# Residual block: group norm, two weight-quantised 3x3 convolutions, two batch norms

A Trainium2 kernel in raw Bass, and a series of changes to it. Each change is traced through the code, then its result is given.

Each of the sixteen image pairs fills the 128 partitions; 13 slots in `slots` hold them, and three pairs are spilled to DRAM by DMAs on the sync queue. In phase 0 the vector engine computes group-norm statistics, the scalar engine writes the high part `hi` and the vector engine the remainder `lo` into `split`, the tensor engine runs `conv` in four rounds per pair into three PSUM buffers, and `evacuate` on the scalar engine writes each round back over the slot. Phase 1 repeats this with the first batch norm and ReLU folded into `hi` and `lo`, and a last loop applies the second batch norm and adds the skip path. Batch statistics come from `bn_stats` on the vector engine and from accumulated sums on the scalar engine. Counting semaphores such as `hi_ready`, `lo_ready`, `round_done`, `evacuated` and `bn_seen` order the engines.

## The inputs

The reference program's inputs, by name, type and shape:

~~~text
x: float32 [32, 64, 56, 56]
L0_conv_w1: float32 [64, 64, 3, 3]
L0_conv_b1: float32 [64]
L0_conv_gamma1: float32 [64]
L0_conv_beta1: float32 [64]
L0_conv_w2: float32 [64, 64, 3, 3]
L0_conv_b2: float32 [64]
L0_conv_gamma2: float32 [64]
L0_conv_beta2: float32 [64]
~~~

## The kernel

This version passes the check below. Parts that the changes do not touch are left out, as marked.

~~~python
from contextlib import ExitStack
import concourse.bass as bass
from concourse import mybir
F32 = mybir.dt.float32
F16 = mybir.dt.float16
BF16 = mybir.dt.bfloat16
U32 = mybir.dt.uint32
ALU = mybir.AluOpType
ACT = mybir.ActivationFunctionType
AX = mybir.AxisListType
P = 128
GN_EPS = 1e-5
BN_EPS = 1e-5
QMAX = 127.0
ROUND = 12582912.0
GN_SCALE = 512.0
GN_GAIN = GN_SCALE * 2.0 ** 0.5
BN_SCALE = 64.0
def conv_block_kernel(nc, x, w1, b1, g1, be1, w2, b2, g2, be2, out):
    NIMG, C, H, W = x.shape
    assert C == 64 and H == 56 and W == 56 and NIMG == 32
    NP = NIMG // 2
    PIX = H * W
    J = H // 2
    KB = J + 1
    AREA = 2 * KB * W
    RB = 7
    CH = RB * W
    NQ = J // RB
    NT = C * 9
    RES = 13
    SPILL = NP - RES
    LEAD = 2
    NJ = 2
    NPC = 4
    BUF = (0, 1, 2, 1)
    GN_CHUNK = 8 * W
    NGN = PIX // GN_CHUNK
# ... lines 39 to 42 left out
    ACT_MADE = [(t, j) for t in range(3) for j in range(1, 4)]
    SUMMED = {(t, q) for t in range(4, 13) for q in (0, 2, 3)} | {(13, 0), (13, 2), (14, 0), (14, 2),
                                                                 (15, 0), (15, 1), (15, 2)}
    BN_PLAN = {4: [(0, 0)], 5: [(0, 1), (4, 1)], 6: [(0, 2), (0, 3), (5, 1)], 7: [(1, 0), (6, 1)],
# ... lines 47 to 49 left out
    BN_ORDER = [[r for t in sorted(BN_PLAN) for r in BN_PLAN[t]], [(t, q) for t in range(NP) for q in range(NQ)]]
    BN_GROUPS = ((16, 29, 30), (16, 32, 48, 63, 64))
    assert sorted([*SUMMED, *BN_ORDER[0]]) == BN_ORDER[1]
    SPILL_AT = (6, 8, 10)
    with ExitStack() as ctx:
        def sb(name, shape, dt):
            return ctx.enter_context(nc.sbuf_tensor(name, shape, dt))
        def psum(name, shape, dt):
            return ctx.enter_context(nc.psum_tensor(name, shape, dt))
        def sem(name):
            return ctx.enter_context(nc.semaphore(name))
        y1_spill = nc.dram_tensor("y1_spill", [SPILL, P, AREA], F32, kind="Internal").ap()
        y2_spill = nc.dram_tensor("y2_spill", [SPILL, P, PIX], F32, kind="Internal").ap()
# ... lines 63 to 65 left out
        used = 0
        def part(n):
            nonlocal used
            used += n
            assert used <= AREA
            return xa[:, used - n:used]
        wraw = [part(NT)[0:C], part(NT)[0:C]]
        wq = [part(NT // 2).bitcast(BF16)[0:C].rearrange("o (t i) -> o t i", t=9) for _ in range(2)]
        identf = part(C)[0:C]
        identb = part(C // 2).bitcast(BF16)[0:C]
        wabsb = part(P)[0:C]
        par_rows = part(P)[0:32]
        ones = part(P)
        idx = part(32)
        idxt = part(32)
        eye = part(32)
        neg_half = part(1)
        pos_round = part(1)[0:C]
        ysums = part(2 * len(SUMMED)).rearrange("p (k n) -> p k n", k=2)
        ytotal = part(2)
        squares = part(CH).bitcast(BF16).rearrange("p (s m) -> p s m", s=2)
        neg_round = part(1)[0:C]
        wmat = [sb(f"wmat{n}", [P, 9, C], BF16) for n in (1, 2)]
        bn_avg = sb("bn_avg", [P, P], F32)
        par = sb("par", [P, 6], F32)
        wabs = sb("wabs", [P, 2], F32)
        wstat = sb("wstat", [P, 4], F32)
        qscale = sb("qscale", [P, 2], F32)
        evac_scale = sb("evac_scale", [P, 2], F32)
        pow2 = sb("pow2", [P, 2], F32)
        pabs = sb("pabs", [P, 2], F32)
        warm = sb("warm", [P, 1], F32)
        gn_tup = sb("gn_tup", [P, 2, NGN, 6], F32)
# ... lines 99 to 132 left out
        wmat_ready = sem("wmat_ready")
        evac_scale_ready = sem("evac_scale_ready")
        x0_loaded = [sem(f"x0_loaded{n}") for n in range(4)]
        x_loaded = [None, *[sem(f"x_loaded{t}") for t in range(1, NP)]]
# ... lines 137 to 140 left out
        gn_sd_ready = sem("gn_sd_ready")
        gn_chain = sem("gn_chain")
        gn_pool = sem("gn_pool")
        gn_scale_ready = sem("gn_scale_ready")
        gn_coef_ready = sem("gn_coef_ready")
        act_ready = sem("act_ready")
        direct_act = [sem(f"direct_act{n}") for n in (1, 2)]
        hi_ready = [sem(f"hi_ready{n}") for n in (1, 2)]
        lo_ready = [sem(f"lo_ready{n}") for n in (1, 2)]
        round_done = [sem(f"round_done{n}") for n in (1, 2)]
        evacuated = [sem(f"evacuated{n}") for n in (1, 2)]
        bn_seen = [sem(f"bn_seen{n}") for n in (1, 2)]
        half_taken = [sem(f"half_taken{n}") for n in (1, 2)]
        half_seen = [sem(f"half_seen{n}") for n in (1, 2)]
        bn_step = [sem(f"bn_step{n}") for n in (1, 2)]
        bn_sums = [sem(f"bn_sums{n}") for n in (1, 2)]
        bn_combined = [sem(f"bn_combined{n}") for n in (1, 2)]
        bn_chain = [sem(f"bn_chain{n}") for n in (1, 2)]
        bn_var_ready = [sem(f"bn_var_ready{n}") for n in (1, 2)]
        bn_sd_ready = [sem(f"bn_sd_ready{n}") for n in (1, 2)]
        bn_coef_ready = [sem(f"bn_coef_ready{n}") for n in (1, 2)]
        halo_done = sem("halo_done")
        y1_spilled = [sem(f"y1_spilled{n}") for n in range(SPILL)]
        y1_loaded = [sem(f"y1_loaded{n}") for n in range(SPILL)]
        y2_spilled = [sem(f"y2_spilled{n}") for n in range(SPILL)]
        y2_loaded = [sem(f"y2_loaded{n}") for n in range(SPILL)]
        skip_coef = sem("skip_coef")
        x3_loaded = [sem(f"x3_loaded{b}") for b in range(3)]
        u_ready = sem("u_ready")
        sum_ready = sem("sum_ready")
        out_ready = sem("out_ready")
        first_stored = [sem(f"first_stored{n}") for n in range(SPILL)]
        out_stored = sem("out_stored")
        A1, B1, A2 = bn_w[:, 0, 8:9], bn_w[:, 0, 9:10], bn_w[:, 1, 8:9]
        def pair_view(t, i):
            return t[2 * i:2 * i + 2].rearrange("n c h w -> (n c) (h w)")
        def piece(ap, ph, j):
            flat = lambda a: a.rearrange("p s r w -> p s (r w)")
            if ph == 0:
                v = ap[:, 0:2 * (J - 1) * W].rearrange("p (s r w) -> p s r w", s=2, w=W)
                first, stop = ((0, 9), (9, 16), (16, 23), (23, J - 1))[j]
                return [flat(v[:, :, first:stop])] + ([ap[:, 2 * (J - 1) * W:PIX]] if j == 3 else [])
            v = ap.rearrange("p (s r w) -> p s r w", s=2, w=W)
            first, stop = ((0, 10), (10, 17), (17, 24), (24, KB))[j]
            return [flat(v[:, :, first:stop])]
        def whole(ap, ph):
            return ap[:, 0:PIX] if ph == 0 else ap
        def slot_of(ph, t):
            return slots[:, (t % RES) if ph == 0 else SLOT2[t]]
        def hi_of(t):
            return split[:, t % 2, 0]
        def lo_of(t):
            return split[:, t % 2, 1]
        def round_rows(slot, ph, q):
            if ph == 0:
                v = slot.rearrange("p (s m) -> p s m", s=2)[:, :, W:]
            else:
                v = slot[:, 0:PIX].rearrange("p (s m) -> p s m", s=2)
            return v[:, :, q * CH:(q + 1) * CH]
        x3_buffers = [xa[:, 0:PIX]] + [
            split[:, k].rearrange("p h a -> p (h a)").bitcast(F32)[:, 0:PIX] for k in range(2)]
        spread_ps = stat_ps[:, 0:C]
        params_ps = wt_ps[:, NT:NT + 12].bitcast(F32)
        combined_ps = stat_ps[:, C + 8:C + 10]
        block = ctx.enter_context(nc.Block())
        @block.sync
        def _(sp):
            rows = 16 * W
            for n in range(4):
                stop = min(PIX, (n + 1) * rows)
                sp.dma_start(slots[:, 0, n * rows:stop], pair_view(x, 0)[:, n * rows:stop]).then_inc(x0_loaded[n], 16)
            for t in range(1, RES - 1):
                sp.dma_start(slots[:, t, 0:PIX], pair_view(x, t)).then_inc(x_loaded[t], 16)
            sp.wait_ge(lo_ready[0], NQ + 1)
            sp.dma_start(slots[:, RES - 1, 0:PIX], pair_view(x, RES - 1)).then_inc(x_loaded[RES - 1], 16)
            for t in range(NP):
                s = t % RES
                v = slots[:, s].rearrange("p (s r w) -> p s r w", s=2, w=W)
                sp.wait_ge(evacuated[0], NQ * (t + 1))
                if t >= 1:
                    sp.wait_ge(halo_done, 32 * t)
                sp.dma_start(v[C:P, :, 0, :], v[0:C, :, J, :]).then_inc(halo_done, 16)
                sp.dma_start(v[0:C, :, 0, :], v[C:P, :, 1, :]).then_inc(halo_done, 16)
                if t in SPILL_AT:
                    n = SPILL_AT.index(t)
                    sp.wait_ge(bn_seen[0], BN_ORDER[0].index((n, NQ - 1)) + 1)
                    sp.dma_start(y1_spill[n], slots[:, n]).then_inc(y1_spilled[n], 16)
                if t - 1 in SPILL_AT:
                    n = SPILL_AT.index(t - 1)
                    sp.wait_ge(y1_spilled[n], 16)
                    sp.dma_start(slots[:, n, 0:PIX], pair_view(x, RES + n)).then_inc(x_loaded[RES + n], 16)
            for t in range(SPILL):
                sp.wait_ge(evacuated[1], NQ * (t + 1))
                sp.dma_start(y2_spill[t], slots[:, SLOT2[t], 0:PIX]).then_inc(y2_spilled[t], 16)
                if t == 0:
                    sp.wait_ge(lo_ready[1], NQ)
                    sp.dma_start(x3_buffers[0], pair_view(x, PAIR3[0])).then_inc(x3_loaded[0], 16)
                sp.wait_ge(bn_seen[1], NQ * (t + 1))
                sp.wait_ge(y2_spilled[t], 16)
                sp.dma_start(slots[:, SLOT2[NP - SPILL + t]], y1_spill[t]).then_inc(y1_loaded[t], 16)
            sp.wait_ge(round_done[1], NQ * (NP - 1))
            sp.dma_start(x3_buffers[1], pair_view(x, PAIR3[1])).then_inc(x3_loaded[1], 16)
            sp.wait_ge(round_done[1], NQ * NP)
            sp.dma_start(x3_buffers[2], pair_view(x, PAIR3[2])).then_inc(x3_loaded[2], 16)
            for u in range(NP):
                dst, src = pair_view(out, PAIR3[u]), slots[:, SLOT3[u], 0:PIX]
                stored = first_stored[u] if u < SPILL else out_stored
                for k in range(4):
                    if u > 0 and k < 3:
                        continue
                    cols = slice(k * PIX // 4, (k + 1) * PIX // 4) if u == 0 else slice(0, PIX)
                    sp.wait_ge(out_ready, 4 * u + k + 1)
                    sp.dma_start(dst[:, cols], src[:, cols]).then_inc(stored, 16)
                if u + 3 < NP:
                    sp.dma_start(x3_buffers[u % 3], pair_view(x, PAIR3[u + 3])).then_inc(x3_loaded[u % 3], 16)
                if SPILL <= u < 2 * SPILL:
                    n = u - SPILL
                    sp.wait_ge(first_stored[n], 64 if n == 0 else 16)
                    sp.dma_start(slots[:, SLOT3[NP - SPILL + n], 0:PIX], y2_spill[n]).then_inc(y2_loaded[n], 16)
            sp.wait_ge(out_stored, 16 * (NP - SPILL))
        @block.gpsimd
        def _(pool):
            def evacuation_scale(n):
                pool.wait_ge(qscale_ready, n + 1)
                nc.gpsimd.tensor_scalar(evac_scale[:, n:n + 1], qscale[:, n:n + 1],
                                        1.0 / (GN_SCALE, BN_SCALE)[n], None, ALU.mult).then_inc(evac_scale_ready, 1)
                pool.wait_ge(evac_scale_ready, n + 1)
            nc.gpsimd.memset(identf, 0.0).then_inc(consts_set, 1)
            pool.wait_ge(consts_set, 1)
# ... lines 270 to 285 left out
            STEPS = 7
# ... lines 287 to 310 left out
        def _(sc):
            sc.dma_start(wraw[0], w1.rearrange("o i a b -> o (i a b)")).then_inc(weights_loaded[0], 16)
            for r, v in enumerate((b1, g1, be1, b2, g2, be2)):
                sc.dma_start(par_rows[r:r + 1].rearrange("r (h c) -> r h c", h=2),
                             v.rearrange("(r c) -> r c", r=1).unsqueeze(1).to_broadcast([1, 2, C])).then_inc(params_loaded, 16)
            sc.dma_start(wraw[1], w2.rearrange("o i a b -> o (i a b)")).then_inc(weights_loaded[1], 16)
            def affine(ph, t):
                if ph == 0:
                    return ACT.Identity, gn_b_all[:, t:t + 1], gn_s_all[:, t:t + 1]
                return ACT.Relu, B1, A1
            def wait_source(ph, t):
                if ph == 0:
                    sc.wait_ge(gn_coef_ready, t + 1)
                elif t >= NP - SPILL:
                    sc.wait_ge(y1_loaded[t - (NP - SPILL)], 16)
                else:
                    sc.wait_ge(halo_done, 32 * (PAIR2[t] + 1))
            def hi_whole(ph, t):
                func, bias, scale = affine(ph, t)
                wait_source(ph, t)
                nc.scalar.activation(whole(hi_of(t), ph), whole(slot_of(ph, t), ph), func, bias=bias,
                                     scale=scale).then_inc(hi_ready[ph], NQ)
            def hi_piece(ph, t, j):
                func, bias, scale = affine(ph, t)
                if j == 0:
                    wait_source(ph, t)
                for h, a in zip(piece(hi_of(t), ph, j), piece(slot_of(ph, t), ph, j)):
                    ins = nc.scalar.activation(h, a, func, bias=bias, scale=scale)
                ins.then_inc(hi_ready[ph], 1)
            def hi_and_act(t, j):
                hi_piece(0, t, j)
                func, bias, scale = affine(0, t)
                for a in piece(slot_of(0, t), 0, j):
                    ins = nc.scalar.activation(a, a, func, bias=bias, scale=scale)
                ins.then_inc(act_ready, 1)
            summed = 0
            summed_rounds = [NQ * t + q for t, q in sorted(SUMMED)]
            def evacuate(ph, t, q):
                nonlocal summed
                sc.wait_ge(round_done[ph], NQ * t + q + 1)
                if ph == 0 and t < NPC:
                    sc.wait_ge(lo_ready[0], NQ * t + min(q + 2, NQ))
                if ph == 1 and q == 0 and t < 2:
                    if t == 0:
                        sc.wait_ge(hi_ready[1], NQ)
                        sc.wait_ge(direct_act[1], NQ)
                    else:
                        sc.wait_ge(lo_ready[1], 2 * NQ)
                dst = round_rows(slot_of(ph, t), ph, q)
                src, bias, scale = conv_ps[:, BUF[q], :, 0:CH], par[:, 3 * ph:3 * ph + 1], evac_scale[:, ph:ph + 1]
                total = None
                if ph == 0 and (t, q) in SUMMED:
                    if summed:
                        sc.wait_ge(evacuated[0], summed_rounds[summed - 1] + 1)
                    nc.scalar.activation(squares, src, ACT.Square, bias=bias, scale=scale,
                                         accum_out=ysums[:, 1, summed:summed + 1])
                    total = ysums[:, 0, summed:summed + 1]
                    summed += 1
                if (t, q) == (NP - 1, NQ - 1):
                    nc.scalar.activation(dst[:, 1], src[:, 1], ACT.Identity, bias=bias, scale=scale).then_inc(half_taken[ph], 1)
                    sc.wait_ge(half_seen[ph], 1)
                    dst, src = dst[:, 0], src[:, 0]
                nc.scalar.activation(dst, src, ACT.Identity, bias=bias, scale=scale, accum_out=total).then_inc(evacuated[ph], 1)
            def weight_round(n):
                sc.wait_ge(inverse_ready, n + 1)
                nc.scalar.activation(wraw[n], wraw[n], ACT.Identity, bias=pos_round,
                                     scale=wstat[0:C, n + 2:n + 3]).then_inc(rounded, 1)
            def weight_quantise(n):
                sc.wait_ge(rounded, n + 1)
                nc.scalar.activation(wq[n], wraw[n].rearrange("o (i t) -> o t i", t=9), ACT.Identity,
                                     bias=neg_round).then_inc(quantised, 1)
            def gn_sqrt(t):
                sc.wait_ge(gn_var_ready, t + 1)
                nc.scalar.activation(gn_sd[:, :], gn_tmp[:, t % 2, 2:3], ACT.Sqrt).then_inc(gn_sd_ready, 1)
            sc.wait_ge(consts_set, 7)
            nc.scalar.activation(warm[:, :], ones[:, 0:1], ACT.Sqrt)
            sc.wait_ge(params_spread, 1)
            nc.scalar.copy(par[:, :], params_ps).then_inc(params_ready, 1)
            weight_round(0)
            gn_sqrt(0)
            weight_quantise(0)
            hi_piece(0, 0, 0)
            sc.wait_ge(params_ready, 1)
            sc.wait_ge(evac_scale_ready, 1)
            hi_and_act(0, 1)
            hi_and_act(0, 2)
# ... lines 397 to 438 left out
            def bn_sqrt(ph):
                sc.wait_ge(bn_var_ready[ph], 1)
                nc.scalar.activation(bn_sd[:, ph:ph + 1], bn_w[:, ph, 3:4], ACT.Sqrt, scale=-1.0).then_inc(bn_sd_ready[ph], 1)
            bn_sqrt(0)
            sc.wait_ge(bn_coef_ready[0], 1)
            sc.wait_ge(evac_scale_ready, 2)
            for j in range(4):
                hi_piece(1, 0, j)
# ... lines 447 to 460 left out
            bn_sqrt(1)
            sc.wait_ge(skip_coef, 3)
            for u in range(NP):
                s = slots[:, SLOT3[u]]
                if u >= NP - SPILL:
                    sc.wait_ge(y2_loaded[u - (NP - SPILL)], 16)
                i = PAIR3[u]
                if u == 0:
                    for k in range(4):
                        cols = s[:, k * PIX // 4:(k + 1) * PIX // 4]
                        nc.scalar.activation(cols, cols, ACT.Identity, bias=skip_b[:, i:i + 1],
                                             scale=A2).then_inc(u_ready, 1)
                else:
                    nc.scalar.activation(s[:, 0:PIX], s[:, 0:PIX], ACT.Identity, bias=skip_b[:, i:i + 1],
                                         scale=A2).then_inc(u_ready, 4)
        @block.vector
        def _(dve):
            def chain(semaphore):
                n = 0
                def step(ins):
                    nonlocal n
                    n += 1
                    ins.then_inc(semaphore, 1)
                    dve.wait_ge(semaphore, n)
                return step
            setup_step = chain(setup_chain)
            gn_step = chain(gn_chain)
            def make_identities():
                setup_step(nc.vector.memset(idx[:, 0:1], 0.0))
                for n in (1, 2, 4, 8, 16):
                    setup_step(nc.vector.tensor_scalar(idx[:, n:2 * n], idx[:, 0:n], float(n), None, ALU.add))
                setup_step(nc.vector.transpose(idxt, idx))
                nc.vector.tensor_tensor(eye, idxt, idx, ALU.is_equal).then_inc(eye_made, 1)
                dve.wait_ge(eye_made, 1)
                dve.wait_ge(consts_set, 1)
                nc.vector.tensor_copy(identf[0:32, 0:32], eye[0:32])
                setup_step(nc.vector.tensor_copy(identf[32:C, 32:C], eye[32:C]))
                nc.vector.tensor_copy(identb, identf).then_inc(ident_made, 1)
            def weight_absmax(n):
                dve.wait_ge(weights_loaded[n], 16)
                setup_step(nc.vector.tensor_reduce(wabs[0:C, n:n + 1], wraw[n], AX.X, ALU.max, apply_absolute_value=True))
                dve.wait_ge(consts_set, 7)
                nc.vector.tensor_scalar(wabsb, ones[0:C, :], wabs[0:C, n:n + 1], None, ALU.mult).then_inc(absmax_ready, 1)
            def weight_scale(n):
                dve.wait_ge(absmax_spread, n + 1)
                setup_step(nc.vector.tensor_reduce(wstat[:, n:n + 1], spread_ps, AX.X, ALU.max))
                nc.vector.tensor_scalar(qscale[:, n:n + 1], wstat[:, n:n + 1], 1.0 / QMAX, None, ALU.mult).then_inc(qscale_ready, 1)
                dve.wait_ge(qscale_ready, n + 1)
                nc.vector.reciprocal(wstat[:, n + 2:n + 3], qscale[:, n:n + 1]).then_inc(inverse_ready, 1)
            def power_of_two():
                dve.wait_ge(params_ready, 1)
                setup_step(nc.vector.tensor_reduce(pabs[:, 0:1], par[:, 1:3], AX.X, ALU.add, apply_absolute_value=True))
                setup_step(nc.vector.tensor_scalar(pabs[:, 1:2].bitcast(U32), pabs[:, 0:1].bitcast(U32), 0x7F800000, None,
                                                   ALU.bitwise_and))
                setup_step(nc.vector.tensor_scalar(pow2[:, 0:1], pabs[:, 1:2], 2.0 ** -60, None, ALU.max))
                setup_step(nc.vector.reciprocal(pabs[:, 0:1], pow2[:, 0:1]))
                setup_step(nc.vector.tensor_scalar(pow2[:, 1:2], pabs[:, 0:1], BN_SCALE, None, ALU.mult))
                setup_step(nc.vector.tensor_scalar(bn_affine[:, 0, 0:1], par[:, 1:2], 0.5, pow2[:, 1:2], ALU.mult, ALU.mult))
                setup_step(nc.vector.tensor_scalar(bn_affine[:, 0, 1:2], par[:, 2:3], pow2[:, 1:2], None, ALU.mult))
                setup_step(nc.vector.tensor_scalar(bn_affine[:, 1, 0:1], par[:, 4:5], 0.5, None, ALU.mult))
                setup_step(nc.vector.tensor_copy(bn_affine[:, 1, 1:2], par[:, 5:6]))
            def conv1_matrix():
                dve.wait_ge(transposed, 1)
                nc.vector.tensor_copy(wmat[0][:, :, :].rearrange("p t o -> p (t o)"), wt_ps[:, 0:NT]).then_inc(wmat_ready, 1)
            def conv2_matrix():
                dve.wait_ge(transposed, 2)
                nc.vector.tensor_scalar(wmat[1][:, :, :].rearrange("p t o -> p (t o)"), wt_ps[:, 0:NT], pow2[:, 0:1], None,
                                        ALU.mult).then_inc(wmat_ready, 1)
            def gn_stats(t, first=0, stop=NGN):
                m = t % 2
                if first == 0:
# ... lines 532 to 539 left out
                if stop == NGN:
                    ins.then_inc(gn_tuples, 1)
            def gn_aggregate(t):
                m = t % 2
                dve.wait_ge(gn_tuples, t + 1)
                if t >= 2:
                    dve.wait_ge(gn_coef_ready, t - 1)
                nc.vector.bn_aggr(gn_mv[:, m, :], gn_tup[:, m].rearrange("p a b -> p (a b)")).then_inc(gn_aggregated, 1)
                dve.wait_ge(gn_aggregated, t + 1)
                nc.vector.stream_shuffle(gn_swap[:, m, :], gn_mv[:, m, :], [n ^ 1 for n in range(32)]).then_inc(gn_swapped, 1)
            def gn_variance(t):
                m = t % 2
                tmp = lambda c: gn_tmp[:, m, c:c + 1]
                dve.wait_ge(gn_swapped, t + 1)
                nc.vector.tensor_tensor(gn_sum[:, m, :], gn_mv[:, m, :], gn_swap[:, m, :], ALU.add)
                gn_step(nc.vector.tensor_tensor(tmp(0), gn_mv[:, m, 0:1], gn_swap[:, m, 0:1], ALU.subtract))
                gn_step(nc.vector.tensor_scalar(tmp(1), tmp(0), tmp(0), 0.5, ALU.mult, ALU.mult))
                nc.vector.tensor_scalar(tmp(2), gn_sum[:, m, 1:2], tmp(1), 2 * GN_EPS, ALU.add, ALU.add).then_inc(gn_var_ready, 1)
            def gn_coefficients(t):
                m = t % 2
                tmp = lambda c: gn_tmp[:, m, c:c + 1]
                dve.wait_ge(gn_sd_ready, t + 1)
                gn_step(nc.vector.reciprocal(tmp(3), gn_sd[:, :]))
                gn_step(nc.vector.tensor_scalar(tmp(4), tmp(3), tmp(3), tmp(2), ALU.mult, ALU.mult))
                gn_step(nc.vector.tensor_scalar(tmp(5), tmp(4), -0.5 * GN_GAIN, 1.5 * GN_GAIN, ALU.mult, ALU.add))
                gn_step(nc.vector.tensor_tensor(gn_s_all[:, t:t + 1], tmp(5), tmp(3), ALU.mult))
                nc.vector.tensor_scalar(gn_b_all[:, t:t + 1], gn_s_all[:, t:t + 1], gn_sum[:, m, 0:1], -0.5, ALU.mult,
                                        ALU.mult).then_inc(gn_coef_ready, 1)
            acted = [0, 0]
            def apart(ph, t, j):
                return (t < 2 and j == 0) if ph == 0 else t == 0
            def area_of(ph, t, j):
                if apart(ph, t, j):
                    return slots[:, RES - 1] if ph == 0 else xa
                return slot_of(ph, t)
            def act(ph, t, j=None):
                scale, bias = (gn_s_all[:, t:t + 1], gn_b_all[:, t:t + 1]) if ph == 0 else (A1, B1)
                views = lambda ap: [whole(ap, ph)] if j is None else piece(ap, ph, j)
                if not apart(ph, t, j):
                    dve.wait_ge(hi_ready[ph], NQ * t + (NQ if j is None else j + 1))
                elif ph == 0:
                    dve.wait_ge(gn_coef_ready, t + 1)
                for a, s in zip(views(area_of(ph, t, j)), views(slot_of(ph, t))):
                    ins = nc.vector.tensor_scalar(a, s, scale, bias, ALU.mult, ALU.add)
                ins.then_inc(direct_act[ph], 1)
                acted[ph] += 1
            def lo(ph, t, j=None):
                views = lambda ap: [whole(ap, ph)] if j is None else piece(ap, ph, j)
                dve.wait_ge(hi_ready[ph], NQ * t + (NQ if j is None else j + 1))
                if ph == 0 and (t, j) in ACT_MADE:
                    dve.wait_ge(act_ready, ACT_MADE.index((t, j)) + 1)
                else:
                    dve.wait_ge(direct_act[ph], acted[ph])
                for a, h, l in zip(views(area_of(ph, t, j)), views(hi_of(t)), views(lo_of(t))):
                    if ph == 0:
                        ins = nc.vector.tensor_tensor(l, a, h, ALU.subtract)
                    else:
                        ins = nc.vector.scalar_tensor_tensor(out=l, in0=a, scalar=0.0, in1=h, op0=ALU.max, op1=ALU.subtract)
                ins.then_inc(lo_ready[ph], NQ if j is None else 1)
            def act_and_lo(ph, t, j=None):
                act(ph, t, j)
                lo(ph, t, j)
            bn_steps = [chain(s) for s in bn_step]
            taken = [0, 0]
            def bn_stats(ph, *rounds):
                for t, q in rounds:
                    n = taken[ph]
                    assert BN_ORDER[ph][n] == (t, q)
                    g = sum(n >= stop for stop in BN_GROUPS[ph])
                    first = BN_GROUPS[ph][g - 1] if g else 0
                    if n == first and g:
                        dve.wait_ge(bn_sums[ph], g)
                    last = (t, q) == (NP - 1, NQ - 1)
                    if last:
                        dve.wait_ge(round_done[ph], NQ * NP)
                        dve.wait_ge(evac_scale_ready, ph + 1)
                        rows = conv_ps[:, BUF[q], :, 0:CH]
                    else:
                        dve.wait_ge(evacuated[ph], NQ * t + q + 1)
                        rows = round_rows(slot_of(ph, t), ph, q)
                    for s in range(2):
                        if last and s == 1:
                            ins.then_inc(half_seen[ph], 1)
                            dve.wait_ge(half_taken[ph], 1)
                        ins = nc.vector.bn_stats(bn_tup[:, 2 * (n - first) + s, :], rows[:, s, :])
                    ins.then_inc(bn_seen[ph], 1)
                    taken[ph] += 1
                    if n + 1 == BN_GROUPS[ph][g]:
                        bn_accumulate(ph, first, n + 1, last)
            def bn_accumulate(ph, first, stop, raw):
                step = bn_steps[ph]
                mean, second = bn_mv[:, 0:1], bn_mv[:, 1:2]
                dve.wait_ge(bn_seen[ph], stop)
                step(nc.vector.bn_aggr(bn_mv[:, :], bn_tup[:, 0:2 * (stop - first), :].rearrange("p a b -> p (a b)")))
                if raw:
                    scale = evac_scale[:, ph:ph + 1]
                    nc.vector.tensor_scalar(mean, mean, scale, par[:, 3 * ph:3 * ph + 1], ALU.mult, ALU.add)
                    step(nc.vector.tensor_scalar(second, second, scale, scale, ALU.mult, ALU.mult))
                step(nc.vector.scalar_tensor_tensor(out=second, in0=mean, scalar=mean, in1=second, op0=ALU.mult, op1=ALU.add))
                nc.vector.scalar_tensor_tensor(out=bn_acc[ph][:, :], in0=bn_mv[:, :], scalar=float(stop - first) / NQ,
                                               in1=bn_acc[ph][:, :], op0=ALU.mult, op1=ALU.add).then_inc(bn_sums[ph], 1)
                dve.wait_ge(bn_sums[ph], BN_GROUPS[ph].index(stop) + 1)
            def bn_add_summed():
                step = bn_steps[0]
                dve.wait_ge(evacuated[0], NQ * NP - 1)
                step(nc.vector.tensor_reduce(ytotal, ysums, AX.X, ALU.add))
                step(nc.vector.scalar_tensor_tensor(out=bn_acc[0][:, :], in0=ytotal, scalar=1.0 / PIX, in1=bn_acc[0][:, :],
                                                    op0=ALU.mult, op1=ALU.add))
            def bn_coefficients(ph):
                step = chain(bn_chain[ph])
                v = lambda c: bn_w[:, ph, c:c + 1]
                mean, neg_mean, neg_var, root = v(0), v(4), v(3), v(5)
                half_gamma, beta = bn_affine[:, ph, 0:1], bn_affine[:, ph, 1:2]
                dve.wait_ge(bn_combined[ph], 1)
                step(nc.vector.tensor_copy(bn_w[:, ph, 0:2], combined_ps))
                step(nc.vector.scalar_tensor_tensor(out=v(2), in0=mean, scalar=mean, in1=v(1), op0=ALU.mult, op1=ALU.subtract))
                nc.vector.tensor_scalar(neg_var, v(2), 0.0, BN_EPS, ALU.min, ALU.subtract).then_inc(bn_var_ready[ph], 1)
                step(nc.vector.tensor_scalar(neg_mean, mean, -1.0, None, ALU.mult))
                dve.wait_ge(bn_sd_ready[ph], 1)
                step(nc.vector.reciprocal(root, bn_sd[:, ph:ph + 1]))
                nc.vector.tensor_tensor(v(7), root, half_gamma, ALU.mult)
                step(nc.vector.scalar_tensor_tensor(out=v(6), in0=root, scalar=root, in1=neg_var, op0=ALU.mult, op1=ALU.mult))
                step(nc.vector.scalar_tensor_tensor(out=v(8), in0=v(6), scalar=3.0, in1=v(7), op0=ALU.add, op1=ALU.mult))
                shift = nc.vector.scalar_tensor_tensor(out=v(9), in0=v(8), scalar=neg_mean, in1=beta, op0=ALU.mult, op1=ALU.add)
                if ph == 0:
                    shift.then_inc(bn_coef_ready[0], 1)
                else:
                    step(shift)
                    nc.vector.tensor_scalar(skip_b[:, :], gn_b_all[:, :], v(9), None, ALU.add).then_inc(skip_coef, 1)
            def skip_coefficients():
                nc.vector.tensor_scalar(skip_s[:, :], gn_s_all[:, :], 1.0 / GN_SCALE, None, ALU.mult).then_inc(skip_coef, 1)
                nc.vector.tensor_scalar(gn_b_all[:, :], gn_b_all[:, :], 1.0 / GN_SCALE, None, ALU.mult).then_inc(skip_coef, 1)
                dve.wait_ge(skip_coef, 2)
# ... lines 673 to 723 left out
            for t in range(4, NP):
# ... lines 725 to 727 left out
                if t + 1 < NP:
                    act_and_lo(0, t + 1)
                if t == NP - 5:
                    weight_absmax(1)
                if t == NP - 3:
                    weight_scale(1)
                if t == NP - 2:
                    power_of_two()
                if t == NP - 1:
                    conv2_matrix()
                    bn_stats(0, *BN_PLAN[t][:-1])
                    bn_add_summed()
                    bn_stats(0, BN_PLAN[t][-1])
                else:
                    bn_stats(0, *BN_PLAN[t])
            bn_coefficients(0)
            dve.wait_ge(bn_coef_ready[0], 1)
            act(1, 0, 0)
            act(1, 0, 1)
            lo(1, 0, 0)
            act(1, 0, 2)
            lo(1, 0, 1)
            act(1, 0, 3)
            lo(1, 0, 2)
            lo(1, 0, 3)
            act_and_lo(1, 1, 0)
            bn_stats(1, (0, 0))
            act_and_lo(1, 1, 1)
            act_and_lo(1, 1, 2)
            bn_stats(1, (0, 1))
            act_and_lo(1, 1, 3)
            bn_stats(1, (0, 2))
            for t in range(1, NP):
                bn_stats(1, (t - 1, 3))
                if t == 1:
                    skip_coefficients()
                if t + 1 < NP:
                    act_and_lo(1, t + 1)
                bn_stats(1, (t, 0), (t, 1), (t, 2))
            bn_stats(1, (NP - 1, 3))
            bn_coefficients(1)
            for u in range(NP):
                s, xs = slots[:, SLOT3[u]], x3_buffers[u % 3]
                dve.wait_ge(x3_loaded[u % 3], 16 * (u // 3 + 1))
                for k in range(4):
                    if u > 0 and k < 3:
# ... lines 774 to 783 left out
        def _(pe):
            def keep_warm(n, count):
                for _ in range(count):
                    nc.tensor.matmul(conv_ps[:, 0, 0, 0:CH], wmat[n][:, 0:2, :].rearrange("p t o -> p (t o)"),
                                     wmat[n][:, :, :].rearrange("p t o -> p (t o)")[:, 0:CH], start=True, stop=True)
            def spread_absmax(n):
                pe.wait_ge(absmax_ready, n + 1)
                nc.tensor.transpose(spread_ps, wabsb, identf).then_inc(absmax_spread, 1)
            def weight_transposes(n):
                pe.wait_ge(quantised, n + 1)
                for tap in range(9):
                    for h in range(2):
                        mm = nc.tensor.transpose(wt_ps[C * h:C * h + C, tap * C:tap * C + C], wq[n][:, tap, :], identb)
                mm.then_inc(transposed, 1)
            TAPS = ((1, 1), (1, 0), (1, 2), (0, 1), (0, 0), (0, 2), (2, 1), (2, 0), (2, 2))
            def one_tile(ph, n, part, k, q, a, b, last):
                ky, kx = TAPS[n]
                src = part[C * a:C * a + C, k]
                bank = conv_ps[C * b:C * b + C, BUF[q], a, 0:CH].rearrange("p (r w) -> p r w", w=W)
                w0, w1 = max(0, 1 - kx), min(W, W + 1 - kx)
                lhs = wmat[ph][C * a:C * a + C, ky * 3 + kx, :]
                half = b if ph == 0 else a
                r0 = 1 if half == 0 and q == 0 and ky == 0 else 0
                r1 = RB - 1 if half == 1 and q == NQ - 1 and ky == 2 else RB
                if ph == 0:
                    rows = src[:, 0:PIX].rearrange("p (r w) -> p r w", w=W)
                    top = J * b + RB * q + ky - 1
                else:
                    rows = src.rearrange("p (s r w) -> p s r w", s=2, w=W)[:, b]
                    top = RB * q + ky
                    if half == 0 and q == NQ - 1 and ky == 2:
                        nc.tensor.matmul(bank[:, RB - 1, w0:w1], lhs, rows[:, 0, w0 + kx - 1:w1 + kx - 1], start=False, stop=False)
                        r1 = RB - 1
                return nc.tensor.matmul(bank[:, r0:r1, w0:w1], lhs, rows[:, top + r0:top + r1, w0 + kx - 1:w1 + kx - 1],
                                        start=n == 0 and part is hi_all, stop=last)
            hi_all, lo_all = split[:, :, 0], split[:, :, 1]
            def conv(ph, t, pieced=False, after=None):
                for q in range(NQ):
                    if q == 3:
                        pe.wait_ge(evacuated[ph], t * NQ + 2)
                    elif t >= 1:
                        pe.wait_ge(evacuated[ph], t * NQ + (-3, 0, -1)[q])
                    for part, ready in ((hi_all, hi_ready), (lo_all, lo_ready)):
                        if pieced:
                            pe.wait_ge(ready[ph], NQ * t + q + 1)
                        elif q == 0:
                            pe.wait_ge(ready[ph], t * NQ + NQ)
                        for n in range(9):
                            for a in range(2):
                                for b in range(2):
                                    mm = one_tile(ph, n, part, t % 2, q, a, b, n == 8 and part is lo_all)
                    mm.then_inc(round_done[ph], 1)
                    if after and q in after:
# ... lines 837 to 839 left out
            pe.wait_ge(params_loaded, 6 * 16)
            nc.tensor.transpose(params_ps, par_rows[0:6], identf[0:6, 0:6]).then_inc(params_spread, 1)
            spread_absmax(0)
            keep_warm(1, 8)
# ... lines 844 to 854 left out
            def bn_combine(ph):
                pe.wait_ge(averages_made, 8)
                pe.wait_ge(bn_sums[ph], len(BN_GROUPS[ph]))
                nc.tensor.matmul(combined_ps, bn_avg[:, :], bn_acc[ph][:, :], start=True, stop=True).then_inc(bn_combined[ph], 1)
            pe.wait_ge(evacuated[0], NQ * NP - 3)
            pe.wait_ge(wmat_ready, 2)
            keep_warm(1, 16)
            bn_combine(0)
            keep_warm(1, 18)
            pe.wait_ge(evacuated[0], NQ * NP)
            conv(1, 0, True)
            conv(1, 1, True)
# ... lines 867 to 869 left out
_INS = ['x', 'L0_conv_w1', 'L0_conv_b1', 'L0_conv_gamma1', 'L0_conv_beta1',
        'L0_conv_w2', 'L0_conv_b2', 'L0_conv_gamma2', 'L0_conv_beta2']
def kernel(**inputs):
# ... lines 873 to 878 left out
    for name in _INS:
        a = _np.ascontiguousarray(inputs[name])
        arrays[f"in_{name}_dram"] = a
        args.append(nc.dram_tensor(f"in_{name}_dram", a.shape, _mybir.dt.from_np(a.dtype), kind="ExternalInput").ap())
    shape = inputs["x"].shape
    args.append(nc.dram_tensor("out_0_dram", shape, _mybir.dt.float32, kind="ExternalOutput").ap())
# ... lines 885 to 888 left out
~~~

## The check

Each version is built for the chip and then run in the instruction-level simulator with its race detector on. The run must end, and the outputs must be finite and agree with the reference within bounds. A version can fail by a data race (a PSUM bank conflict among them), a semaphore race, a deadlock, NaN or inf, wrong values, a read of memory that it has not written, or a refusal by the build. The simulator fills memory that was never written with NaN and refuses most reads of bytes that still belong to an earlier tile.

## Change 1, to the kernel above

~~~diff
--- before.py
+++ after.py
@@ -83,7 +83,6 @@
         pos_round = part(1)[0:C]
         ysums = part(2 * len(SUMMED)).rearrange("p (k n) -> p k n", k=2)
         ytotal = part(2)
-        squares = part(CH).bitcast(BF16).rearrange("p (s m) -> p s m", s=2)
         neg_round = part(1)[0:C]
         wmat = [sb(f"wmat{n}", [P, 9, C], BF16) for n in (1, 2)]
         bn_avg = sb("bn_avg", [P, P], F32)
@@ -150,8 +149,6 @@
         round_done = [sem(f"round_done{n}") for n in (1, 2)]
         evacuated = [sem(f"evacuated{n}") for n in (1, 2)]
         bn_seen = [sem(f"bn_seen{n}") for n in (1, 2)]
-        half_taken = [sem(f"half_taken{n}") for n in (1, 2)]
-        half_seen = [sem(f"half_seen{n}") for n in (1, 2)]
         bn_step = [sem(f"bn_step{n}") for n in (1, 2)]
         bn_sums = [sem(f"bn_sums{n}") for n in (1, 2)]
         bn_combined = [sem(f"bn_combined{n}") for n in (1, 2)]
@@ -344,32 +341,19 @@
                     ins = nc.scalar.activation(a, a, func, bias=bias, scale=scale)
                 ins.then_inc(act_ready, 1)
             summed = 0
-            summed_rounds = [NQ * t + q for t, q in sorted(SUMMED)]
             def evacuate(ph, t, q):
                 nonlocal summed
                 sc.wait_ge(round_done[ph], NQ * t + q + 1)
                 if ph == 0 and t < NPC:
                     sc.wait_ge(lo_ready[0], NQ * t + min(q + 2, NQ))
-                if ph == 1 and q == 0 and t < 2:
-                    if t == 0:
-                        sc.wait_ge(hi_ready[1], NQ)
-                        sc.wait_ge(direct_act[1], NQ)
-                    else:
-                        sc.wait_ge(lo_ready[1], 2 * NQ)
                 dst = round_rows(slot_of(ph, t), ph, q)
                 src, bias, scale = conv_ps[:, BUF[q], :, 0:CH], par[:, 3 * ph:3 * ph + 1], evac_scale[:, ph:ph + 1]
                 total = None
                 if ph == 0 and (t, q) in SUMMED:
-                    if summed:
-                        sc.wait_ge(evacuated[0], summed_rounds[summed - 1] + 1)
-                    nc.scalar.activation(squares, src, ACT.Square, bias=bias, scale=scale,
+                    nc.scalar.activation(dst, src, ACT.Square, bias=bias, scale=scale,
                                          accum_out=ysums[:, 1, summed:summed + 1])
                     total = ysums[:, 0, summed:summed + 1]
                     summed += 1
-                if (t, q) == (NP - 1, NQ - 1):
-                    nc.scalar.activation(dst[:, 1], src[:, 1], ACT.Identity, bias=bias, scale=scale).then_inc(half_taken[ph], 1)
-                    sc.wait_ge(half_seen[ph], 1)
-                    dst, src = dst[:, 0], src[:, 0]
                 nc.scalar.activation(dst, src, ACT.Identity, bias=bias, scale=scale, accum_out=total).then_inc(evacuated[ph], 1)
             def weight_round(n):
                 sc.wait_ge(inverse_ready, n + 1)
@@ -612,15 +596,11 @@
                     last = (t, q) == (NP - 1, NQ - 1)
                     if last:
                         dve.wait_ge(round_done[ph], NQ * NP)
-                        dve.wait_ge(evac_scale_ready, ph + 1)
                         rows = conv_ps[:, BUF[q], :, 0:CH]
                     else:
                         dve.wait_ge(evacuated[ph], NQ * t + q + 1)
                         rows = round_rows(slot_of(ph, t), ph, q)
                     for s in range(2):
-                        if last and s == 1:
-                            ins.then_inc(half_seen[ph], 1)
-                            dve.wait_ge(half_taken[ph], 1)
                         ins = nc.vector.bn_stats(bn_tup[:, 2 * (n - first) + s, :], rows[:, s, :])
                     ins.then_inc(bn_seen[ph], 1)
                     taken[ph] += 1
@@ -742,14 +722,8 @@
                     bn_stats(0, *BN_PLAN[t])
             bn_coefficients(0)
             dve.wait_ge(bn_coef_ready[0], 1)
-            act(1, 0, 0)
-            act(1, 0, 1)
-            lo(1, 0, 0)
-            act(1, 0, 2)
-            lo(1, 0, 1)
-            act(1, 0, 3)
-            lo(1, 0, 2)
-            lo(1, 0, 3)
+            for j in range(NQ):
+                act_and_lo(1, 0, j)
             act_and_lo(1, 1, 0)
             bn_stats(1, (0, 0))
             act_and_lo(1, 1, 1)
@@ -812,7 +786,7 @@
                     rows = src.rearrange("p (s r w) -> p s r w", s=2, w=W)[:, b]
                     top = RB * q + ky
                     if half == 0 and q == NQ - 1 and ky == 2:
-                        nc.tensor.matmul(bank[:, RB - 1, w0:w1], lhs, rows[:, 0, w0 + kx - 1:w1 + kx - 1], start=False, stop=False)
+                        nc.tensor.matmul(bank[:, RB - 1, w0:w1], lhs, rows[:, 0, w0 + kx - 1:w1 + kx - 1], start=False, stop=last)
                         r1 = RB - 1
                 return nc.tensor.matmul(bank[:, r0:r1, w0:w1], lhs, rows[:, top + r0:top + r1, w0 + kx - 1:w1 + kx - 1],
                                         start=n == 0 and part is hi_all, stop=last)
~~~

The change writes the squares into `dst`, drops waits in `evacuate` and `bn_stats`, removes `half_taken` and `half_seen`, reorders phase 1's first pieces and sets one matmul's `stop` to `last`. Two things are to be checked: whether the Square and Identity writes to `dst` are ordered, and whether all reads of phase 1's first two slots finish before `evacuate` overwrites them.

The first entry of `sorted(SUMMED)` is `(4, 0)`, whose `evacuate` waits for `round_done[0]` at 17. `nc.scalar.activation(dst, src, ACT.Square, ...)` then writes 2 x 392 elements per partition of slot 4 and increments nothing. The Identity activation follows with no wait between and writes the same `dst`. The Trainium skill (ScalarE: Activation LUTs) says back-to-back ACTIVATEs overlap, so issue order does not end the Square before the Identity starts. Two writes to the same bytes of `slots` are unordered: the race is here.

In phase 1, round 0 of `conv(1, 0, True)` needs only piece 0. `evacuate(1, 0, 0)` then overwrites rows 0 to 6 and 28 to 34 on `round_done[1]` alone. Row 28 belongs to piece 3, which `act(1, 0, 3)` can still be reading; `lo(1, 1, 3)` stands the same way to pair 1. This second fault comes later, since phase 1 follows all of phase 0.

A third, at round `(15, 3)`, is also later than pair 4: without `half_seen` and `half_taken` the scalar and vector engines read the same `conv_ps` banks unordered.

Verdict: it fails with a data race.

Result: the version failed with a data race.

~~~text
RaceCondition: Single-core race (core 0)
WRITE(slots) without proper synchronization with prior op WRITE(slots) which is Activation instruction #65, but this WRITE is only synchronized with Activation instructions through #61.
Prior Instruction I-608 : ACT Activation wait:S[round_done1]>=17 out=[dt.float32@slots_set+13048:[[42224, 128], [1624, 2], [1, 392]], dt.float32@xa_set+2340:[[3248, 128], [1, 1]]] in=[dt.float32@conv_ps_set:[[3072, 128], [512, 2], [1, 392]], dt.float32@par_set:[[6, 128], [1, 1]], dt.float32@evac_scale_set:[[2, 128], [1, 1]], 0] func=ActivationFunctionType.Square 
[cut]
~~~

## Change 2, to the kernel above

~~~diff
--- before.py
+++ after.py
@@ -232,12 +232,14 @@
             for t in range(SPILL):
                 sp.wait_ge(evacuated[1], NQ * (t + 1))
                 sp.dma_start(y2_spill[t], slots[:, SLOT2[t], 0:PIX]).then_inc(y2_spilled[t], 16)
-                if t == 0:
-                    sp.wait_ge(lo_ready[1], NQ)
-                    sp.dma_start(x3_buffers[0], pair_view(x, PAIR3[0])).then_inc(x3_loaded[0], 16)
+            for t in range(SPILL):
+                sp.wait_ge(evacuated[1], NQ * (t + SPILL + 1))
                 sp.wait_ge(bn_seen[1], NQ * (t + 1))
                 sp.wait_ge(y2_spilled[t], 16)
                 sp.dma_start(slots[:, SLOT2[NP - SPILL + t]], y1_spill[t]).then_inc(y1_loaded[t], 16)
+            sp.wait_ge(evacuated[1], NQ * (2 * SPILL + 1))
+            sp.wait_ge(lo_ready[1], NQ)
+            sp.dma_start(x3_buffers[0], pair_view(x, PAIR3[0])).then_inc(x3_loaded[0], 16)
             sp.wait_ge(round_done[1], NQ * (NP - 1))
             sp.dma_start(x3_buffers[1], pair_view(x, PAIR3[1])).then_inc(x3_loaded[1], 16)
             sp.wait_ge(round_done[1], NQ * NP)
~~~

The change issues all `y2_spill` stores first, then the `y1_spill` reloads behind later `evacuated[1]` counts, and the `x3_buffers[0]` load last. Two things are to be checked: whether every wait in the new `sp` order can be met without a transfer queued behind it, and whether each slot's `y2_spill` store and `bn_stats` reads end before its `y1_spill` reload.

With `NQ` = 4 and `SPILL` = 3, the stores wait for `evacuated[1]` at 4, 8, 12, the reloads at 16, 20, 24 and the `x3_buffers[0]` load at 28. The scalar engine first needs a reload for pair 13, in `wait_source`. `hi_of(13)` is `split[:, 1, 0]`, which `conv(1, 11)` reads, so that `hi` follows this conv, whose last round waits for `evacuated[1]` at 46. The scalar queue is strict FIFO (Trainium skill, TensorE: Matmul & The Clock Gate), so at least 46 evacuations stand ahead of it and 28 is reached with no reload. `bn_seen[1]` at 4, 8, 12 concerns pairs 0 to 2, and `x3_loaded[0]` is awaited only in the vector engine's last loop. No circle closes.

Store t waits for all four rounds of pair t. Reload t still has both guards directly before it: `bn_seen[1]` at 4(t+1) ends the four `bn_stats` of pair t, since `BN_ORDER[1]` goes pair by pair, and `y2_spilled[t]` at 16 is the store's full increment. `xa` is read in phase 1 only by pair 0's `lo`, and `lo_ready[1]` at 4 covers that.

Verdict: it passes the check.

Result: the version passed the check.

## Change 3, to the kernel above

~~~diff
--- before.py
+++ after.py
@@ -612,7 +612,6 @@
                     last = (t, q) == (NP - 1, NQ - 1)
                     if last:
                         dve.wait_ge(round_done[ph], NQ * NP)
-                        dve.wait_ge(evac_scale_ready, ph + 1)
                         rows = conv_ps[:, BUF[q], :, 0:CH]
                     else:
                         dve.wait_ge(evacuated[ph], NQ * t + q + 1)
~~~

The change removes the vector engine's wait on `evac_scale_ready` before the last round of `bn_stats` in each phase. Two things are to be checked: whether the remaining waits order the write of `evac_scale[:, 0:1]` before `bn_accumulate` reads it in phase 0, and whether they order the write of `evac_scale[:, 1:2]` before the same read in phase 1.

`evac_scale[:, 0:1]` is written on gpsimd, and that instruction takes `evac_scale_ready` to 1. The scalar engine executes `sc.wait_ge(evac_scale_ready, 1)` before `hi_and_act(0, 1)`, and no `evacuate` is called ahead of it. Every increment of `evacuated[0]` therefore follows the write. On the vector engine `bn_add_summed` waits for `evacuated[0]` at 4 * 16 - 1 = 63, and it stands before `bn_stats(0, BN_PLAN[t][-1])`. Only that last round, the group from 29 to 30, calls `bn_accumulate` with `raw` true and reads the scale. The write precedes the read through the scalar engine.

`evac_scale[:, 1:2]` brings the count to 2. The scalar engine waits for 2 before `hi_piece(1, 0, j)`, which gives the first increments of `hi_ready[1]`. `lo(1, 0, 0)` on the vector engine waits for `hi_ready[1]` at 1, long before round `(15, 3)`. The rounds `(15, 0)` to `(15, 2)` also wait for `evacuated[1]` up to 63 ahead of the last group, 63 to 64, the only one of phase 1 that reads this column. Both reads stay ordered.

Verdict: it passes the check.

Result: the version passed the check.
